# A change to a kernel

A Trainium2 kernel in raw Bass. Each change is traced through the code before it is run; then its result is given, and at the end why.

## The inputs

From the reference program:

~~~python
kernel_name = 'mk_dlrm_tower_d1_rec_r8_6a60c3'
~~~

The reference program's inputs, by name, type and shape:

~~~text
dense_ctx: float32 [512, 16]
ids: int32 [512, 39]
tbl_0: float32 [125000, 16]
tbl_1: float32 [1000, 16]
tbl_2: float32 [1000, 16]
tbl_3: float32 [1250, 16]
tbl_4: float32 [1250, 16]
tbl_5: float32 [1000, 16]
tbl_6: float32 [125000, 16]
tbl_7: float32 [125000, 16]
tbl_8: float32 [1250, 16]
tbl_9: float32 [1250, 16]
tbl_10: float32 [12500, 16]
tbl_11: float32 [1000, 16]
tbl_12: float32 [12500, 16]
tbl_13: float32 [125000, 16]
tbl_14: float32 [1250, 16]
tbl_15: float32 [1250, 16]
tbl_16: float32 [1000, 16]
tbl_17: float32 [1250, 16]
tbl_18: float32 [125000, 16]
tbl_19: float32 [1000, 16]
tbl_20: float32 [1000, 16]
tbl_21: float32 [1000, 16]
tbl_22: float32 [12500, 16]
tbl_23: float32 [1250, 16]
tbl_24: float32 [1250, 16]
tbl_25: float32 [1250, 16]
tbl_26: float32 [125000, 16]
tbl_27: float32 [1250, 16]
tbl_28: float32 [1000, 16]
tbl_29: float32 [125000, 16]
tbl_30: float32 [125000, 16]
tbl_31: float32 [12500, 16]
tbl_32: float32 [12500, 16]
tbl_33: float32 [1250, 16]
tbl_34: float32 [125000, 16]
tbl_35: float32 [1250, 16]
tbl_36: float32 [1000, 16]
tbl_37: float32 [1000, 16]
tbl_38: float32 [12500, 16]
W_top1: float32 [400, 512]
b_top1: float32 [512]
W_top2: float32 [512, 256]
b_top2: float32 [256]
W_top3: float32 [256, 1]
L0_rec_f0: float32 [1521, 128]
L0_rec_f1: float32 [4992, 128]
L0_rec_f2: float32 [4992, 128]
~~~

## The kernel

This version passes the check below.

~~~python
import numpy as np
import concourse.bass as bass
from concourse import mybir
from contextlib import ExitStack
B, F, D, M = 512, 39, 16, 128
P = 128
BLOCKS = B // P
TB = P // D
CHUNKS = 4
TILES = 4
CPOS = TILES * P
CB = TILES * TB
LO = 64
KX = LO + F
SH = 3
NT = 7
NSHIFT = (F + 1) // 2
PR = SH * F
FG = 4
NG = 10
ZF = TB * F
ZC = ZF + TB
PAD = 2 * TB
H1, H2 = 512, 256
DC = 16
def fields(g):
    return range(FG * g, min(FG * (g + 1), F))
ACT_GROUPS = [0, 2, 4, 6, 8, 9]
DVE_GROUPS = [1, 3, 5, 7]
NA, ND = len(ACT_GROUPS), len(DVE_GROUPS)
DVE_FIELDS = sum(len(fields(g)) for g in DVE_GROUPS)
POOL_GROUPS = 4
FOLDS = POOL_GROUPS
SUMS = 5
SLOTS = TILES * NG
Z_G = 3
SUM_G = {1: 0, 3: 1, 5: 2, 7: 3, 8: 4, 9: 5}
T_SLOT = {(2, 27): 0, (2, 36): 1, (2, 39): 2, (3, 6): 3}
X0T_SLOT = 9
REP_SLOT = 10
ROLL_SLOT = {11 + 5 * t // 2: t for t in range(NT)}
L0_SLOT = {15 + 5 * t // 2: t for t in range(NT)}
X1_SLOT = 32
EARLY = 9
def slots_back(k, n, back):
    return divmod(k * SLOTS + n - back, SLOTS)
def program(nc, ids, tables, w0a, w0b, w1, w2, wt1, bt1, wt2, bt2, wt3, ctx_t, sel_d, selt_d, ident_d, mask_d, out):
    f32 = mybir.dt.float32
    f32r = mybir.dt.float32r
    i32 = mybir.dt.int32
    ALU = mybir.AluOpType
    ACT = mybir.ActivationFunctionType
    AX = mybir.AxisListType
    stack = ExitStack()
    with stack:
        def sb(name, shape, dt=f32):
            return stack.enter_context(nc.sbuf_tensor(name, shape, dt))
        def pb(name):
            return stack.enter_context(nc.psum_tensor(name, [P, 512], f32))
        def sem(name):
            return stack.enter_context(nc.semaphore(name))
        w1h = sb("w1h", [P, F, M], f32r)
        w1l = sb("w1l", [P, F, M], f32r)
        w2s = sb("w2s", [P, F, M])
        z_all = sb("z_all", [P, F, PAD + B])
        w1raw = z_all[:, :, :].rearrange("p f b -> p (f b)")[:, 0:F * M]
        w0braw = z_all[0:PR, :, :].rearrange("p f b -> p (f b)")[:, F * M:F * M + NT * M]
        selraw = z_all[0:KX, :, :].rearrange("p f b -> p (f b)")[:, 7000:7000 + (NT + 1) * PR]
        seltraw = z_all[0:KX, :, :].rearrange("p f b -> p (f b)")[:, 8000:8000 + F + 1]
        w0s = sb("w0s", [PR, NT, M])
        x1h = sb("x1h", [P, 2, CPOS], f32r)
        x1l = sb("x1l", [P, 2, CPOS], f32r)
        xs = sb("xs", [P, P, D], f32r)
        sel = sb("sel", [KX, NT + 1, PR], f32r)
        selt = sb("selt", [KX, F + 1], f32r)
        ident = sb("ident", [P, P])
        mask = sb("mask", [P, TB])
        bdiag = sb("bdiag", [P, TILES, ZC])
        x0t = sb("x0t", [P, 2, TILES, F + 1])
        cur1 = sb("cur1", [P, TILES, M])
        acc = sb("acc", [P, 2, 2, M])
        fold = sb("fold", [P, 2, FG * M])
        out0 = sb("out0", [P, B])
        out1 = sb("out1", [P, PAD + B])
        idx = sb("idx", [P, F], i32)
        b1c = sb("b1c", [P, H1 // P])
        b2c = sb("b2c", [P, H2 // P])
        w3c = sb("w3c", [P, H2 // P])
        ctx_sb = sb("ctx_sb", [DC, B])
        yrow = sb("yrow", [1, B])
        arena = sb("arena", [P, 5744])
        prod = arena[:, 0:3072].rearrange("p (s f m) -> p s f m", s=NA, f=FG)
        rep = arena[0:PR, 3072:3584]
        z = arena[0:PR, 3584:5120].rearrange("p (s n) -> p s n", s=3)
        emb = arena[:, 5120:5120 + F * D].rearrange("p (f d) -> p f d", d=D)
        wt1_sb = arena[:, 0:2048].rearrange("p (k n) -> p k n", k=4)
        wt2_sb = arena[:, 2048:3072].rearrange("p (k n) -> p k n", k=4)
        h1 = arena[:, 3072:5120].rearrange("p (k n) -> p k n", k=4)
        out2 = arena[:, 5120:5632]
        h2 = fold
        ya = [pb("ya0"), pb("ya1")]
        yd = [pb("yd0"), pb("yd1")]
        roll = [pb("roll0"), pb("roll1")]
        c0 = pb("c0")
        misc = pb("misc")
        first_banks = [ya[0], yd[0], ya[1], yd[1]]
        idx_in = sem("idx_in")
        const_in = sem("const_in")
        w1_in = sem("w1_in")
        late_in = sem("late_in")
        mlp_in = sem("mlp_in")
        emb_in = sem("emb_in")
        out_done = sem("out_done")
        pads_zero = sem("pads_zero")
        startup = sem("startup")
        sel_ready = sem("sel_ready")
        w0_ready = sem("w0_ready")
        w1h_ready = sem("w1h_ready")
        w1l_ready = sem("w1l_ready")
        emb_used = sem("emb_used")
        t_start = sem("t_start")
        misc_full = sem("misc_full")
        misc_free = sem("misc_free")
        xs_hi = sem("xs_hi")
        xs_ready = sem("xs_ready")
        x0t_ready = sem("x0t_ready")
        rep_full = sem("rep_full")
        rep_ready = sem("rep_ready")
        roll_full = sem("roll_full")
        z_ready = sem("z_ready")
        l0_done = sem("l0_done")
        x1_hi = sem("x1_hi")
        x1_ready = sem("x1_ready")
        ya_full = sem("ya_full")
        yd_full = sem("yd_full")
        prod_ready = sem("prod_ready")
        acc_step = sem("acc_step")
        fold_step = sem("fold_step")
        bdiag_ready = sem("bdiag_ready")
        sum_step = sem("sum_step")
        cur1_ready = sem("cur1_ready")
        z_in = sem("z_in")
        o2_full = sem("o2_full")
        o2_ready = sem("o2_ready")
        h1_full = sem("h1_full")
        h1_ready = sem("h1_ready")
        h2_full = sem("h2_full")
        h2_ready = sem("h2_ready")
        y_full = sem("y_full")
        y_ready = sem("y_ready")
        block = stack.enter_context(nc.Block())
        def uses(last):
            order = []
            for k in range(CHUNKS):
                for n in range(SLOTS):
                    if n % NG == Z_G:
                        order.append(("z", k, n // NG))
                    if (k, n) in T_SLOT and not last:
                        order.append(("t", T_SLOT[k, n]))
                    if n == X0T_SLOT and not (last and k == CHUNKS - 1):
                        order.append(("x0t", k))
            return {what: n for n, what in enumerate(order)}
        USES = {False: uses(False), True: uses(True)}
        def misc_use(bt, last, *what):
            return bt * len(USES[False]) + (5 + USES[last][what])
        FLUSH = misc_use(BLOCKS - 1, True, "z", CHUNKS - 1, TILES - 1) + 1
        @block.sync
        def _(sp):
            sp.dma_start(idx[:], ids[0:P, :]).then_inc(idx_in, 16)
            sp.dma_start(selraw, sel_d).then_inc(const_in, 16)
            sp.dma_start(seltraw, selt_d).then_inc(const_in, 16)
            sp.dma_start(ident[:], ident_d).then_inc(const_in, 16)
            sp.dma_start(mask[:], mask_d).then_inc(const_in, 16)
            sp.dma_start(w0s[:].rearrange("p t m -> p (t m)"), w0a).then_inc(const_in, 16)
            sp.dma_start(w0braw, w0b).then_inc(const_in, 16)
            sp.dma_start(w1raw.rearrange("p (f m) -> p f m", m=M), w1.rearrange("(f g) m -> g f m", g=M)).then_inc(w1_in, 16)
            sp.dma_start(w2s[:], w2.rearrange("(f g) m -> g f m", g=M)).then_inc(late_in, 16)
            sp.dma_start(b1c[:], bt1).then_inc(late_in, 16)
            sp.dma_start(b2c[:], bt2).then_inc(late_in, 16)
            sp.dma_start(w3c[:], wt3).then_inc(late_in, 16)
            sp.dma_start(ctx_sb[:], ctx_t).then_inc(late_in, 16)
            with sp.Fori(0, BLOCKS - 1) as bt:
                sp.wait_ge(emb_in, bt * (16 * F) + 16 * F)
                sp.dma_start(idx[:], ids[bass.ds(bt * P + P, P), :]).then_inc(idx_in, 16)
            sp.wait_ge(cur1_ready, BLOCKS * 16 + 2)
            sp.wait_ge(x1_ready, BLOCKS * CHUNKS)
            sp.dma_start(wt1_sb[:, 0:3, :], wt1[0:3 * P, :].rearrange("(k p) n -> p k n", p=P)).then_inc(mlp_in, 16)
            sp.dma_start(wt1_sb[0:DC, 3, :], wt1[3 * P:3 * P + DC, :]).then_inc(mlp_in, 16)
            sp.dma_start(wt2_sb, wt2.rearrange("(k p) n -> p k n", p=P)).then_inc(mlp_in, 16)
            sp.wait_ge(y_ready, 1)
            sp.dma_start(out.rearrange("b o -> o b"), yrow[:]).then_inc(out_done, 16)
            sp.wait_ge(out_done, 16)
        @block.gpsimd
        def _(pool):
            def gather(f):
                nc.gpsimd.indirect_dma_start(emb[:, f, :], None, tables[f],
                                             bass.IndirectOffsetOnAxis(ap=idx[:, f:f + 1], axis=0)).then_inc(emb_in, 16)
            nc.gpsimd.memset(xs[32:LO, :, :].bitcast(f32), 0.0).then_inc(pads_zero, 1)
            pool.wait_ge(idx_in, 16)
            for f in range(F):
                gather(f)
            pool.wait_ge(idx_in, 32)
            pool.wait_ge(emb_used, 1)
            for f in range(EARLY):
                gather(f)
            def tile_sum(tau, q, extra):
                s = q % 2
                total = fold[:, s, :]
                base = (tau + 1) * FOLDS
                def group(j):
                    return prod[:, j, :, :].rearrange("p f m -> p (f m)")
                pool.wait_ge(prod_ready, tau * NA + 4)
                pool.wait_ge(cur1_ready, tau + 1)
                nc.gpsimd.tensor_tensor(total, group(0), group(1), ALU.add).then_inc(fold_step, 1)
                for j in range(2, POOL_GROUPS):
                    extra()
                    pool.wait_ge(prod_ready, tau * NA + j + 3)
                    pool.wait_ge(fold_step, base + j - 1)
                    nc.gpsimd.tensor_tensor(total, total, group(j), ALU.add).then_inc(fold_step, 1)
                extra()
                pool.wait_ge(fold_step, base + POOL_GROUPS - 1)
                nc.gpsimd.tensor_tensor(fold[:, s, 0:2 * M], fold[:, s, 0:2 * M], fold[:, s, 2 * M:4 * M],
                                        ALU.add).then_inc(fold_step, 1)
            def block_body(bt, following):
                rest = list(range(EARLY, F)) if following > 0 else []
                early = list(range(EARLY)) if following > 1 else []
                for t in range(CHUNKS * TILES):
                    if t == 13 and early:
                        pool.wait_ge(idx_in, bt * 16 + 48)
                        pool.wait_ge(emb_used, bt + 2)
                        rest = early
                    def extra():
                        if rest:
                            gather(rest.pop(0))
                    tile_sum(bt * 16 + t, t % TILES, extra)
            with pool.Fori(0, BLOCKS - 2) as bt:
                block_body(bt, 2)
            block_body(BLOCKS - 2, 1)
            block_body(BLOCKS - 1, 0)
        @block.scalar
        def _(act):
            act.sem_inc(misc_free, 1)
            act.sem_inc(prod_ready, 2)
            act.wait_ge(const_in, 16 * 6)
            nc.scalar.activation(sel[:].rearrange("p t r -> p (t r)"), selraw, ACT.Copy).then_inc(sel_ready, 1)
            nc.scalar.activation(selt[:], seltraw, ACT.Copy).then_inc(sel_ready, 1)
            act.wait_ge(w1_in, 16)
            nc.scalar.activation(w1h[:].rearrange("p f m -> p (f m)"), w1raw, ACT.Copy).then_inc(w1h_ready, 1)
            def t_hi(use, j, bank=misc):
                act.wait_ge(misc_full, use + 1)
                act.wait_ge(pads_zero, 1)
                nc.scalar.activation(xs[0:F, :, 4 * j:4 * j + 4], bank[0:F, :].rearrange("p (d b) -> p b d", d=4), ACT.Copy)\
                    .then_inc(xs_hi, 1)
            def x0t_out(c, par, use, first=False):
                act.wait_ge(misc_full, use + 1)
                if not first:
                    act.wait_ge(acc_step, c * (TILES * DVE_FIELDS) + (1 - TILES) * DVE_FIELDS)
                nc.scalar.activation(x0t[:, par, :, :].rearrange("p q f -> p (q f)"), misc[:, 0:TILES * (F + 1)],
                                     ACT.Copy).then_inc(x0t_ready, 1)
                act.wait_ge(x0t_ready, c + 1)
                act.sem_inc(misc_free, 1)
            def rep_out(c):
                act.wait_ge(rep_full, c + 1)
                act.wait_ge(z_ready, c * NT)
                nc.scalar.activation(rep, roll[0][0:PR, :], ACT.Copy).then_inc(rep_ready, 1)
            def x1_hi_out(c, par):
                act.wait_ge(l0_done, c * NT + NT)
                nc.scalar.activation(x1h[:, par, :], c0[:], ACT.Copy).then_inc(x1_hi, 1)
            def z_out(col, use, cnt):
                act.wait_ge(misc_full, use + 1)
                nc.scalar.activation(z_all[:, :, bass.ds(col, TB)].rearrange("p f b -> p b f"),
                                     misc[:, 0:ZF].rearrange("p (b f) -> p b f", f=F), ACT.Copy).then_inc(z_in, 1)
                nc.scalar.activation(out1[:, bass.ds(col, TB)], misc[:, ZF:ZC], ACT.Copy).then_inc(z_in, 1)
                act.wait_ge(z_in, cnt)
                act.sem_inc(misc_free, 1)
            def products(tau, k, q, j):
                g = ACT_GROUPS[j]
                n = tau * NA + j
                bank = ya[j % 2]
                act.wait_ge(ya_full, n + 1)
                if j < POOL_GROUPS:
                    act.wait_ge(fold_step, tau * FOLDS + max(j, 1))
                else:
                    act.wait_ge(sum_step, tau * SUMS + 2 * (j - POOL_GROUPS + 1))
                for i, f in enumerate(fields(g)):
                    last = nc.scalar.activation(prod[:, j, i, :], bank[:, i * M:(i + 1) * M], ACT.Copy,
                                                scale=x0t[:, k % 2, q, f:f + 1])
                last.then_inc(prod_ready, 1)
            for j in range(4):
                t_hi(j, j, first_banks[j])
            x0t_out(0, 0, 4, first=True)
            rep_out(0)
            x1_hi_out(0, 0)
            def block_body(bt, last):
                for k in range(CHUNKS):
                    ahead = not (last and k == CHUNKS - 1)
                    c = bt * CHUNKS + k
                    par = (k + 1) % 2
                    for n in range(SLOTS):
                        q, g = divmod(n, NG)
                        tau = bt * 16 + (k * TILES + q)
                        if g == Z_G + 1:
                            z_out(bt * P + (k * TILES + q) * TB, misc_use(bt, last, "z", k, q), tau * 2 + 2)
                        if not last and slots_back(k, n, 1) in T_SLOT:
                            j = T_SLOT[slots_back(k, n, 1)]
                            t_hi(misc_use(bt, last, "t", j), j)
                        if ahead and n == X0T_SLOT + 1:
                            x0t_out(c + 1, par, misc_use(bt, last, "x0t", k))
                        if ahead and n == REP_SLOT + 1:
                            rep_out(c + 1)
                        if ahead and n == X1_SLOT:
                            x1_hi_out(c + 1, par)
                        if g in ACT_GROUPS:
                            products(tau, k, q, ACT_GROUPS.index(g))
            with act.Fori(0, BLOCKS - 1) as bt:
                block_body(bt, False)
            block_body(BLOCKS - 1, True)
            for i in range(2):
                z_out(B + i * TB, FLUSH + i, 2 * (BLOCKS * 16 + 1 + i))
            act.wait_ge(late_in, 16 * 5)
            for i in range(H1 // P):
                act.wait_ge(h1_full, i + 1)
                nc.scalar.activation(h1[:, i, :], [ya[0], yd[0], ya[1], yd[1]][i][:], ACT.Relu, bias=b1c[:, i:i + 1])\
                    .then_inc(h1_ready, 1)
            for i in range(H2 // P):
                act.wait_ge(h2_full, i + 1)
                nc.scalar.activation(h2[:, i, :], roll[i][:], ACT.Relu, bias=b2c[:, i:i + 1]).then_inc(h2_ready, 1)
        @block.vector
        def _(dve):
            nc.vector.memset(cur1[:, 2:4, :], 0.0).then_inc(startup, 1)
            nc.vector.memset(acc[:, 1, :, :], 0.0).then_inc(startup, 1)
            nc.vector.memset(fold[:, 1, 0:2 * M], 0.0).then_inc(startup, 1)
            nc.vector.memset(bdiag[:, 2:4, :], 0.0).then_inc(startup, 1)
            nc.vector.memset(prod[:, 4:6, :, :], 0.0).then_inc(startup, 1)
            dve.wait_ge(startup, 5)
            dve.sem_inc(cur1_ready, 1)
            dve.sem_inc(fold_step, FOLDS)
            dve.sem_inc(acc_step, DVE_FIELDS)
            dve.sem_inc(bdiag_ready, 2)
            dve.wait_ge(const_in, 16 * 6)
            for q in range(TILES):
                nc.vector.tensor_copy(bdiag[:, q, ZF:ZC], mask[:]).then_inc(startup, 1)
            nc.vector.tensor_tensor(w0s[:].rearrange("p t m -> p (t m)"), w0s[:].rearrange("p t m -> p (t m)"), w0braw,
                                    ALU.add).then_inc(w0_ready, 1)
            dve.wait_ge(w1h_ready, 1)
            nc.vector.tensor_tensor(w1l[:].rearrange("p f m -> p (f m)"), w1raw,
                                    w1h[:].rearrange("p f m -> p (f m)").bitcast(f32), ALU.subtract).then_inc(w1l_ready, 1)
            def t_lo(n, j, bank=misc):
                dve.wait_ge(xs_hi, n)
                nc.vector.tensor_tensor(xs[LO:KX, :, 4 * j:4 * j + 4], bank[0:F, :].rearrange("p (d b) -> p b d", d=4),
                                        xs[0:F, :, 4 * j:4 * j + 4].bitcast(f32), ALU.subtract).then_inc(xs_ready, 1)
                dve.wait_ge(xs_ready, n)
                dve.sem_inc(misc_free, 1)
            def pair_products(c, t):
                dve.wait_ge(rep_ready, c + 1)
                dve.wait_ge(roll_full, c * NT + t + 1)
                if t >= 3:
                    dve.wait_ge(l0_done, c * NT + t - 2)
                nc.vector.tensor_tensor(z[:, t % 3, :], roll[(t + 1) % 2][0:PR, :], rep, ALU.mult).then_inc(z_ready, 1)
            def x1_lo_out(c, par, sample):
                dve.wait_ge(x1_hi, c + 1)
                nc.vector.tensor_tensor(x1l[:, par, :], c0[:], x1h[:, par, :].bitcast(f32), ALU.subtract)
                nc.vector.tensor_reduce(out0[:, bass.ds(sample, CB)], c0[:].rearrange("p (b d) -> p b d", d=D),
                                        AX.X, ALU.add).then_inc(x1_ready, 1)
            def add_up(tau, q, step):
                both = acc[:, q % 2, :, :].rearrange("p c m -> p (c m)")
                g4 = prod[:, 4, :, :].rearrange("p f m -> p (f m)")
                g5 = prod[:, 5, :, :].rearrange("p f m -> p (f m)")
                if step == 0:
                    dve.wait_ge(acc_step, (tau + 2) * DVE_FIELDS)
                    dve.wait_ge(prod_ready, tau * NA + 7)
                elif step == 2:
                    dve.wait_ge(prod_ready, tau * NA + 8)
                elif step == 4:
                    dve.wait_ge(fold_step, (tau + 2) * FOLDS)
                if step > 0:
                    dve.wait_ge(sum_step, (tau + 1) * SUMS + step)
                if step == 3:
                    nc.vector.tensor_tensor(both[:, 0:M], both[:, 0:M], g5[:, 2 * M:3 * M], ALU.add).then_inc(sum_step, 1)
                elif step < SUMS:
                    part = (g4[:, 0:2 * M], g4[:, 2 * M:4 * M], g5[:, 0:2 * M], None, fold[:, q % 2, 0:2 * M])[step]
                    nc.vector.tensor_tensor(both, both, part, ALU.add).then_inc(sum_step, 1)
                else:
                    nc.vector.tensor_tensor(cur1[:, q, :], both[:, 0:M], both[:, M:2 * M], ALU.add).then_inc(cur1_ready, 1)
            def make_bdiag(c, tau, k, q):
                dve.wait_ge(x0t_ready, c + 1)
                xt = x0t[:, k % 2, q, 0:F].unsqueeze(1).broadcast_to([P, TB, F])
                mk = mask[:].unsqueeze(2).broadcast_to([P, TB, F])
                nc.vector.tensor_tensor(bdiag[:, q, 0:ZF].rearrange("p (b f) -> p b f", f=F), xt, mk, ALU.mult)\
                    .then_inc(bdiag_ready, 1)
            def accumulate(tau, k, q, j):
                g = DVE_GROUPS[j]
                n = tau * ND + j
                bank = yd[j % 2]
                step = (tau + 1) * DVE_FIELDS + (fields(g)[0] - FG * (j + 1))
                dve.wait_ge(yd_full, n + 1)
                if j == 0:
                    dve.wait_ge(cur1_ready, tau + 1)
                for i, f in enumerate(fields(g)):
                    s = x0t[:, k % 2, q, f:f + 1]
                    y = bank[:, i * M:(i + 1) * M]
                    a = acc[:, q % 2, i % 2, :]
                    if j == 0 and i < 2:
                        last = nc.vector.tensor_scalar(a, y, s, None, ALU.mult)
                    else:
                        dve.wait_ge(acc_step, step + i - 1)
                        last = nc.vector.scalar_tensor_tensor(out=a, in0=y, scalar=s, in1=a, op0=ALU.mult, op1=ALU.add)
                    last.then_inc(acc_step, 1)
            for j in range(4):
                t_lo(j + 1, j, first_banks[j])
            for t in range(NT):
                pair_products(0, t)
            x1_lo_out(0, 0, 0)
            def block_body(bt, last):
                for k in range(CHUNKS):
                    ahead = not (last and k == CHUNKS - 1)
                    c = bt * CHUNKS + k
                    for n in range(SLOTS):
                        q, g = divmod(n, NG)
                        tau = bt * 16 + (k * TILES + q)
                        if g == 0:
                            dve.wait_ge(z_in, tau * 2)
                            make_bdiag(c, tau, k, q)
                        if not last and slots_back(k, n, 2) in T_SLOT:
                            j = T_SLOT[slots_back(k, n, 2)]
                            t_lo(bt * 4 + 4 + j + 1, j)
                        if ahead and n - 2 in ROLL_SLOT:
                            pair_products(c + 1, ROLL_SLOT[n - 2])
                        if ahead and n == X1_SLOT + 1:
                            x1_lo_out(c + 1, (k + 1) % 2, bt * P + (k + 1) * CB)
                        if g in DVE_GROUPS:
                            accumulate(tau, k, q, DVE_GROUPS.index(g))
                        if g in SUM_G:
                            add_up(tau - 1, (q - 1) % TILES, SUM_G[g])
            with dve.Fori(0, BLOCKS - 1) as bt:
                block_body(bt, False)
            block_body(BLOCKS - 1, True)
            for step in range(SUMS + 1):
                add_up(BLOCKS * 16 - 1, 3, step)
            dve.wait_ge(o2_full, 1)
            nc.vector.tensor_copy(out2, c0[:]).then_inc(o2_ready, 1)
            dve.wait_ge(y_full, 1)
            nc.vector.tensor_copy(yrow[:], misc[0:1, :]).then_inc(y_ready, 1)
        @block.tensor
        def _(pe):
            mm = nc.tensor.matmul
            def transpose_embeddings(j, bank):
                for i in range(4):
                    d = 4 * j + i
                    last = nc.tensor.transpose(bank[0:F, i * P:(i + 1) * P], emb[:, :, d], ident[:])
                last.then_inc(misc_full, 1)
            def x0t_mm(bt1, k, use):
                pe.wait_ge(xs_ready, bt1 * 4 + 4)
                pe.wait_ge(misc_free, use + 1)
                xv = xs[0:KX, :, :].rearrange("p b d -> p (b d)")
                for q in range(TILES):
                    last = mm(misc[:, q * (F + 1):(q + 1) * (F + 1)], xv[:, k * CPOS + q * P:k * CPOS + (q + 1) * P],
                              selt[:], start=True, stop=True)
                last.then_inc(misc_full, 1)
            def select_mm(bank, s, k):
                xv = xs[0:KX, :, :].rearrange("p b d -> p (b d)")
                return mm(bank[0:PR, :], sel[:, s, :], xv[:, k * CPOS:(k + 1) * CPOS], start=True, stop=True)
            def rep_mm(c, k):
                pe.wait_ge(z_ready, c * NT)
                select_mm(roll[0], NT, k).then_inc(rep_full, 1)
            def roll_mm(c, t, k):
                if t == 1:
                    pe.wait_ge(rep_ready, c + 1)
                if t >= 2:
                    pe.wait_ge(z_ready, c * NT + t - 1)
                select_mm(roll[(t + 1) % 2], t, k).then_inc(roll_full, 1)
            def l0_mm(c, t):
                if t == 0:
                    pe.wait_ge(x1_ready, c)
                pe.wait_ge(z_ready, c * NT + t + 1)
                mm(c0[:], w0s[:, t, :], z[:, t % 3, :], start=(t == 0), stop=(t == NT - 1)).then_inc(l0_done, 1)
            def l1_mm(tau, k, q, g):
                f0, nf = fields(g)[0], len(fields(g))
                par = k % 2
                hi = x1h[:, par, q * P:(q + 1) * P]
                lo = x1l[:, par, q * P:(q + 1) * P]
                wh = w1h[:, f0:f0 + nf, :].rearrange("p f m -> p (f m)")
                wl = w1l[:, f0:f0 + nf, :].rearrange("p f m -> p (f m)")
                if g in ACT_GROUPS:
                    j = ACT_GROUPS.index(g)
                    bank, full, n = ya[j % 2], ya_full, tau * NA + j
                    pe.wait_ge(prod_ready, n + 1)
                else:
                    j = DVE_GROUPS.index(g)
                    bank, full, n = yd[j % 2], yd_full, tau * ND + j
                    done = sum(len(fields(x)) for x in DVE_GROUPS[:j - 1]) if j else -len(fields(DVE_GROUPS[-1]))
                    pe.wait_ge(acc_step, (tau + 1) * DVE_FIELDS + done)
                o = bank[:, 0:nf * M]
                mm(o, hi, wh, start=True, stop=False)
                mm(o, hi, wl, start=False, stop=False)
                mm(o, lo, wh, start=False, stop=True).then_inc(full, 1)
            def z_mm(slot, q, use):
                pe.wait_ge(misc_free, use + 1)
                pe.wait_ge(bdiag_ready, slot + 1)
                pe.wait_ge(cur1_ready, slot + 1)
                mm(misc[:, 0:ZC], cur1[:, q, :], bdiag[:, q, :], start=True, stop=True).then_inc(misc_full, 1)
            pe.wait_ge(const_in, 16 * 6)
            pe.wait_ge(pads_zero, 1)
            pe.wait_ge(emb_in, 16 * F)
            for j in range(4):
                transpose_embeddings(j, first_banks[j])
            pe.wait_ge(misc_full, 4)
            pe.sem_inc(emb_used, 1)
            pe.wait_ge(sel_ready, 2)
            x0t_mm(0, 0, 4)
            rep_mm(0, 0)
            pe.wait_ge(w0_ready, 1)
            roll_mm(0, 0, 0)
            roll_mm(0, 1, 0)
            for t in range(NT):
                l0_mm(0, t)
                if t + 2 < NT:
                    roll_mm(0, t + 2, 0)
            pe.wait_ge(w1h_ready, 1)
            pe.wait_ge(w1l_ready, 1)
            pe.wait_ge(startup, 9)
            def block_body(bt, last):
                for k in range(CHUNKS):
                    ahead = not (last and k == CHUNKS - 1)
                    c = bt * CHUNKS + k
                    nk = (k + 1) % CHUNKS
                    nbt = bt + 1 if k == CHUNKS - 1 else bt
                    pe.wait_ge(x1_ready, c + 1)
                    for n in range(SLOTS):
                        q, g = divmod(n, NG)
                        tau = bt * 16 + (k * TILES + q)
                        if g == Z_G:
                            z_mm(tau, (q - 2) % TILES, misc_use(bt, last, "z", k, q))
                        if not last and (k, n) in T_SLOT:
                            j = T_SLOT[k, n]
                            if j == 0:
                                pe.wait_ge(emb_in, bt * (16 * F) + 32 * F)
                            pe.wait_ge(misc_free, misc_use(bt, last, "t", j) + 1)
                            pe.sem_inc(t_start, 1)
                            transpose_embeddings(j, misc)
                            if j == 3:
                                pe.wait_ge(misc_full, misc_use(bt, last, "t", j) + 1)
                                pe.sem_inc(emb_used, 1)
                        if ahead and n == X0T_SLOT:
                            x0t_mm(nbt, nk, misc_use(bt, last, "x0t", k))
                        if ahead and n == REP_SLOT:
                            rep_mm(c + 1, nk)
                        if ahead and n in ROLL_SLOT:
                            roll_mm(c + 1, ROLL_SLOT[n], nk)
                        if ahead and n in L0_SLOT:
                            l0_mm(c + 1, L0_SLOT[n])
                        l1_mm(tau, k, q, g)
            with pe.Fori(0, BLOCKS - 1) as bt:
                block_body(bt, False)
            block_body(BLOCKS - 1, True)
            for i in range(2):
                z_mm(BLOCKS * 16 + i, 2 + i, FLUSH + i)
            pe.wait_ge(late_in, 16 * 5)
            pe.wait_ge(z_in, 2 * (BLOCKS * 16 + 2))
            for f in range(F):
                last = mm(c0[:], w2s[:, f, :], z_all[:, f, PAD:], start=(f == 0), stop=(f == F - 1))
            last.then_inc(o2_full, 1)
            pe.wait_ge(mlp_in, 16 * 3)
            pe.wait_ge(acc_step, (BLOCKS * 16 + 1) * DVE_FIELDS)
            pe.wait_ge(prod_ready, BLOCKS * 16 * NA + 2)
            banks = [ya[0], yd[0], ya[1], yd[1]]
            for i in range(H1 // P):
                cols = slice(i * P, (i + 1) * P)
                mm(banks[i][:], wt1_sb[:, 0, cols], out0[:], start=True, stop=False)
                mm(banks[i][:], wt1_sb[:, 1, cols], out1[:, PAD:], start=False, stop=False)
                mm(banks[i][:], wt1_sb[0:DC, 3, cols], ctx_sb[:], start=False, stop=False)
            pe.wait_ge(o2_ready, 1)
            for i in range(H1 // P):
                cols = slice(i * P, (i + 1) * P)
                mm(banks[i][:], wt1_sb[:, 2, cols], out2, start=False, stop=True).then_inc(h1_full, 1)
            for kk in range(H1 // P):
                pe.wait_ge(h1_ready, kk + 1)
                for i in range(H2 // P):
                    last = mm(roll[i][:], wt2_sb[:, kk, i * P:(i + 1) * P], h1[:, kk, :], start=(kk == 0),
                              stop=(kk == H1 // P - 1))
                    if kk == H1 // P - 1:
                        last.then_inc(h2_full, 1)
            for kk in range(H2 // P):
                pe.wait_ge(h2_ready, kk + 1)
                last = mm(misc[0:1, :], w3c[:, kk:kk + 1], h2[:, kk, :], start=(kk == 0), stop=(kk == H2 // P - 1))
            last.then_inc(y_full, 1)
def pair_rows():
    f = np.arange(F)
    return [(f * F + (f + s) % F, ((f + s) % F) * F + f) for s in range(NSHIFT)]
def selections():
    s = np.zeros((KX, NT + 1, PR), np.float32)
    for t in range(NT + 1):
        for j in range(SH):
            shift = 0 if t == NT else SH * t + j
            if shift >= NSHIFT:
                continue
            for f in range(F):
                g = (f + shift) % F
                s[g, t, j * F + f] = s[LO + g, t, j * F + f] = 1.0
    return s
def kernel(**inputs):
    import concourse.bacc as _bacc
    from concourse.bass_utils import run_bass_kernel_spmd as _run
    a = {k: np.ascontiguousarray(v) for k, v in inputs.items()}
    w0 = a["L0_rec_f0"]
    w0a = np.zeros((PR, NT, M), w0.dtype)
    w0b = np.zeros((PR, NT, M), w0.dtype)
    for s, (ra, rb) in enumerate(pair_rows()):
        t, j = divmod(s, SH)
        w0a[j * F:(j + 1) * F, t] = w0[ra]
        if s:
            w0b[j * F:(j + 1) * F, t] = w0[rb]
    selt = np.zeros((KX, F + 1), np.float32)
    selt[np.arange(F), np.arange(F)] = selt[LO + np.arange(F), np.arange(F)] = 1.0
    mask = (np.arange(P)[:, None] // D == np.arange(TB)[None, :]).astype(np.float32)
    arrays = {"ids": a["ids"]}
    for f in range(F):
        arrays[f"tbl_{f}"] = a[f"tbl_{f}"]
    arrays.update(
        w0a=w0a.reshape(PR, NT * M), w0b=w0b.reshape(PR, NT * M), w1=a["L0_rec_f1"], w2=a["L0_rec_f2"],
        wt1=a["W_top1"], bt1=np.ascontiguousarray(a["b_top1"].reshape(-1, P).T),
        wt2=a["W_top2"], bt2=np.ascontiguousarray(a["b_top2"].reshape(-1, P).T),
        wt3=np.ascontiguousarray(a["W_top3"].reshape(-1, P).T), ctx_t=np.ascontiguousarray(a["dense_ctx"].T),
        sel=selections().reshape(KX, (NT + 1) * PR), selt=selt, ident=np.eye(P, dtype=np.float32), mask=mask)
    nc = _bacc.Bacc("TRN2", target_bir_lowering=False, num_devices=1)
    d = {k: nc.dram_tensor(f"in_{k}", v.shape, mybir.dt.from_np(v.dtype), kind="ExternalInput").ap()
         for k, v in arrays.items()}
    out = nc.dram_tensor("out_y", (B, 1), mybir.dt.float32, kind="ExternalOutput").ap()
    program(nc, d["ids"], [d[f"tbl_{f}"] for f in range(F)], d["w0a"], d["w0b"], d["w1"], d["w2"], d["wt1"], d["bt1"],
            d["wt2"], d["bt2"], d["wt3"], d["ctx_t"], d["sel"], d["selt"], d["ident"], d["mask"], out)
    r = _run(nc, [{f"in_{k}": v for k, v in arrays.items()}], core_ids=[0])
    return r.results[0]["out_y"]
~~~

## The check

Each version is built for the chip and then run in the instruction-level simulator with its race detector on. The run must end, and the outputs must be finite and agree with the reference within bounds. A version can fail by a data race, a semaphore race, a deadlock, NaN or inf, wrong values, a read of memory that it has not written, or a refusal by the build. The simulator fills memory that was never written with NaN and refuses most reads of bytes that still belong to an earlier tile. The race detector takes semaphore waits and drains, with what follows from them, as order. Queue order serves between TensorE's matmuls and transposes, except in the row-tile case below; on another engine it does not order a compute instruction's write after an earlier compute instruction's read, whatever the distance. It also counts as data races, when nothing orders them, two engines on one PSUM bank and 32-partition quadrant, reads included; two matmuls from different row tiles of one tiling mode into one bank and quadrant; and two Pool instructions in which different Q7 cores both read or both write the same 16 partitions, the cores being counted from each operand's start partition. A wait on an engine's compute instruction covers its earlier compute instructions. Most reads of SBUF or PSUM bytes last written under another tensor's name are refused, padding included.

## Change 1, to the kernel above

~~~diff
--- before.py
+++ after.py
@@ -25,8 +25,8 @@
 DC = 16
 def fields(g):
     return range(FG * g, min(FG * (g + 1), F))
-ACT_GROUPS = [0, 2, 4, 6, 8, 9]
-DVE_GROUPS = [1, 3, 5, 7]
+ACT_GROUPS = [0, 2, 4, 5, 7, 9]
+DVE_GROUPS = [1, 3, 6, 8]
 NA, ND = len(ACT_GROUPS), len(DVE_GROUPS)
 DVE_FIELDS = sum(len(fields(g)) for g in DVE_GROUPS)
 POOL_GROUPS = 4
@@ -34,14 +34,14 @@
 SUMS = 5
 SLOTS = TILES * NG
 Z_G = 3
-SUM_G = {1: 0, 3: 1, 5: 2, 7: 3, 8: 4, 9: 5}
-T_SLOT = {(2, 27): 0, (2, 36): 1, (2, 39): 2, (3, 6): 3}
+SUM_G = {1: 0, 3: 1, 4: 2, 6: 3, 8: 4, 9: 5}
+T_SLOT = {(2, 30): 0, (2, 32): 1, (2, 36): 2, (2, 38): 3}
 X0T_SLOT = 9
 REP_SLOT = 10
 ROLL_SLOT = {11 + 5 * t // 2: t for t in range(NT)}
-L0_SLOT = {15 + 5 * t // 2: t for t in range(NT)}
-X1_SLOT = 32
-EARLY = 9
+L0_SLOT = {17 + 5 * t // 2: t for t in range(NT)}
+X1_SLOT = 34
+EARLY = 16
 def slots_back(k, n, back):
     return divmod(k * SLOTS + n - back, SLOTS)
 def program(nc, ids, tables, w0a, w0b, w1, w2, wt1, bt1, wt2, bt2, wt3, ctx_t, sel_d, selt_d, ident_d, mask_d, out):
@@ -119,6 +119,8 @@
         w1l_ready = sem("w1l_ready")
         emb_used = sem("emb_used")
         t_start = sem("t_start")
+        gather_start = sem("gather_start")
+        t_full = sem("t_full")
         misc_full = sem("misc_full")
         misc_free = sem("misc_free")
         xs_hi = sem("xs_hi")
@@ -155,14 +157,12 @@
                 for n in range(SLOTS):
                     if n % NG == Z_G:
                         order.append(("z", k, n // NG))
-                    if (k, n) in T_SLOT and not last:
-                        order.append(("t", T_SLOT[k, n]))
                     if n == X0T_SLOT and not (last and k == CHUNKS - 1):
                         order.append(("x0t", k))
             return {what: n for n, what in enumerate(order)}
         USES = {False: uses(False), True: uses(True)}
         def misc_use(bt, last, *what):
-            return bt * len(USES[False]) + (5 + USES[last][what])
+            return bt * len(USES[False]) + (1 + USES[last][what])
         FLUSH = misc_use(BLOCKS - 1, True, "z", CHUNKS - 1, TILES - 1) + 1
         @block.sync
         def _(sp):
@@ -209,6 +209,7 @@
                 base = (tau + 1) * FOLDS
                 def group(j):
                     return prod[:, j, :, :].rearrange("p f m -> p (f m)")
+                extra()
                 pool.wait_ge(prod_ready, tau * NA + 4)
                 pool.wait_ge(cur1_ready, tau + 1)
                 nc.gpsimd.tensor_tensor(total, group(0), group(1), ALU.add).then_inc(fold_step, 1)
@@ -225,9 +226,10 @@
                 rest = list(range(EARLY, F)) if following > 0 else []
                 early = list(range(EARLY)) if following > 1 else []
                 for t in range(CHUNKS * TILES):
-                    if t == 13 and early:
+                    if t == 12 and early:
                         pool.wait_ge(idx_in, bt * 16 + 48)
                         pool.wait_ge(emb_used, bt + 2)
+                        pool.sem_inc(gather_start, 1)
                         rest = early
                     def extra():
                         if rest:
@@ -246,8 +248,8 @@
             nc.scalar.activation(selt[:], seltraw, ACT.Copy).then_inc(sel_ready, 1)
             act.wait_ge(w1_in, 16)
             nc.scalar.activation(w1h[:].rearrange("p f m -> p (f m)"), w1raw, ACT.Copy).then_inc(w1h_ready, 1)
-            def t_hi(use, j, bank=misc):
-                act.wait_ge(misc_full, use + 1)
+            def t_hi(n, j, bank):
+                act.wait_ge(t_full, n)
                 act.wait_ge(pads_zero, 1)
                 nc.scalar.activation(xs[0:F, :, 4 * j:4 * j + 4], bank[0:F, :].rearrange("p (d b) -> p b d", d=4), ACT.Copy)\
                     .then_inc(xs_hi, 1)
@@ -287,8 +289,8 @@
                                                 scale=x0t[:, k % 2, q, f:f + 1])
                 last.then_inc(prod_ready, 1)
             for j in range(4):
-                t_hi(j, j, first_banks[j])
-            x0t_out(0, 0, 4, first=True)
+                t_hi(j + 1, j, first_banks[j])
+            x0t_out(0, 0, 0, first=True)
             rep_out(0)
             x1_hi_out(0, 0)
             def block_body(bt, last):
@@ -303,7 +305,7 @@
                             z_out(bt * P + (k * TILES + q) * TB, misc_use(bt, last, "z", k, q), tau * 2 + 2)
                         if not last and slots_back(k, n, 1) in T_SLOT:
                             j = T_SLOT[slots_back(k, n, 1)]
-                            t_hi(misc_use(bt, last, "t", j), j)
+                            t_hi(bt * 4 + 4 + j + 1, j, roll[j % 2])
                         if ahead and n == X0T_SLOT + 1:
                             x0t_out(c + 1, par, misc_use(bt, last, "x0t", k))
                         if ahead and n == REP_SLOT + 1:
@@ -345,12 +347,10 @@
             dve.wait_ge(w1h_ready, 1)
             nc.vector.tensor_tensor(w1l[:].rearrange("p f m -> p (f m)"), w1raw,
                                     w1h[:].rearrange("p f m -> p (f m)").bitcast(f32), ALU.subtract).then_inc(w1l_ready, 1)
-            def t_lo(n, j, bank=misc):
+            def t_lo(n, j, bank):
                 dve.wait_ge(xs_hi, n)
                 nc.vector.tensor_tensor(xs[LO:KX, :, 4 * j:4 * j + 4], bank[0:F, :].rearrange("p (d b) -> p b d", d=4),
                                         xs[0:F, :, 4 * j:4 * j + 4].bitcast(f32), ALU.subtract).then_inc(xs_ready, 1)
-                dve.wait_ge(xs_ready, n)
-                dve.sem_inc(misc_free, 1)
             def pair_products(c, t):
                 dve.wait_ge(rep_ready, c + 1)
                 dve.wait_ge(roll_full, c * NT + t + 1)
@@ -423,9 +423,9 @@
                             make_bdiag(c, tau, k, q)
                         if not last and slots_back(k, n, 2) in T_SLOT:
                             j = T_SLOT[slots_back(k, n, 2)]
-                            t_lo(bt * 4 + 4 + j + 1, j)
-                        if ahead and n - 2 in ROLL_SLOT:
-                            pair_products(c + 1, ROLL_SLOT[n - 2])
+                            t_lo(bt * 4 + 4 + j + 1, j, roll[j % 2])
+                        if ahead and n - 1 in ROLL_SLOT:
+                            pair_products(c + 1, ROLL_SLOT[n - 1])
                         if ahead and n == X1_SLOT + 1:
                             x1_lo_out(c + 1, (k + 1) % 2, bt * P + (k + 1) * CB)
                         if g in DVE_GROUPS:
@@ -448,7 +448,7 @@
                 for i in range(4):
                     d = 4 * j + i
                     last = nc.tensor.transpose(bank[0:F, i * P:(i + 1) * P], emb[:, :, d], ident[:])
-                last.then_inc(misc_full, 1)
+                last.then_inc(t_full, 1)
             def x0t_mm(bt1, k, use):
                 pe.wait_ge(xs_ready, bt1 * 4 + 4)
                 pe.wait_ge(misc_free, use + 1)
@@ -504,10 +504,10 @@
             pe.wait_ge(emb_in, 16 * F)
             for j in range(4):
                 transpose_embeddings(j, first_banks[j])
-            pe.wait_ge(misc_full, 4)
+            pe.wait_ge(t_full, 4)
             pe.sem_inc(emb_used, 1)
             pe.wait_ge(sel_ready, 2)
-            x0t_mm(0, 0, 4)
+            x0t_mm(0, 0, 0)
             rep_mm(0, 0)
             pe.wait_ge(w0_ready, 1)
             roll_mm(0, 0, 0)
@@ -535,11 +535,13 @@
                             j = T_SLOT[k, n]
                             if j == 0:
                                 pe.wait_ge(emb_in, bt * (16 * F) + 32 * F)
-                            pe.wait_ge(misc_free, misc_use(bt, last, "t", j) + 1)
+                                pe.wait_ge(z_ready, c * NT + 2 * NT)
+                            elif j >= 2:
+                                pe.wait_ge(xs_ready, bt * 4 + 4 + j - 1)
                             pe.sem_inc(t_start, 1)
-                            transpose_embeddings(j, misc)
+                            transpose_embeddings(j, roll[j % 2])
                             if j == 3:
-                                pe.wait_ge(misc_full, misc_use(bt, last, "t", j) + 1)
+                                pe.wait_ge(t_full, bt * 4 + 8)
                                 pe.sem_inc(emb_used, 1)
                         if ahead and n == X0T_SLOT:
                             x0t_mm(nbt, nk, misc_use(bt, last, "x0t", k))
~~~

### Trace

1. The diff in order.
 - Group lists: ACT becomes [0,2,4,5,7,9] and DVE [1,3,6,8], which changes the use of `ya`, `yd`, `prod` and `acc`.
 - Slot tables: `SUM_G`, `T_SLOT` and `L0_SLOT` move, `X1_SLOT` goes to 34, and `EARLY` goes to 16.
 - New semaphores: `gather_start` and `t_full`.
 - `uses`/`misc_use`: the "t" uses leave bank `misc`, and the base is 1 instead of 5.
 - Pool: one more `extra()` per tile, and the early point moves to t == 12 with a `gather_start` increment.
 - ACT: `t_hi` waits on `t_full` and reads `roll[j % 2]`. The first `x0t_out` has use 0.
 - DVE: `t_lo` reads `roll[j % 2]` and loses its `xs_ready` wait and its `misc_free` increment. `pair_products` runs one slot after the roll.
 - PE: transposes go to `roll[j % 2]` and increment `t_full`, with new waits on `z_ready` and `xs_ready`.

2. Group counts. ACT has 6 groups: 0, 2, 4, 5, 7 with four fields each and 9 with three (36..38). DVE has 4 groups of four, so `DVE_FIELDS` = 16. `add_up` takes `g5[:, 2 * M:3 * M]` in step 3 as the third field of prod 5, which is group 9. The three-field group is still last, so the shapes match.

3. ACT product waits. For j=4 (group 7) `sum_step` must reach tau*5+2. DVE steps 0 and 1 sit at slots 1 and 3, ahead of slot 7. For j=5 (group 9) tau*5+4 is needed, and step 3 sits at slot 6. In order, provided DVE gets through slot 6.

4. Bank reuse by PE. `done = sum(len(fields(x)) for x in DVE_GROUPS[:j - 1]) if j else -len(...)` gives -4, 0, 4, 8 for j=0..3. For j=2, tau=0, PE waits for `acc_step` >= 16+4 = 20. That is group 1 finished, the last user of `yd[0]`. This formula sums lengths by position, so it follows the new list.

5. DVE accumulation waits. The unchanged line is `step = (tau + 1) * DVE_FIELDS + (fields(g)[0] - FG * (j + 1))`. Does its offset still equal the number of fields already accumulated in the tile?
 - j=0, g=1: 4-4 = 0. Done before: 0.
 - j=1, g=3: 12-8 = 4. Done before: 4.
 - j=2, g=6: 24-12 = 12. Done before: 8.
 - j=3, g=8: 32-16 = 16. Done before: 12.
 The old list gave 20-12 = 8 and 28-16 = 12 in the last two places. The formula holds only where g = 2j+1.

6. Values for tau=0. `dve.sem_inc(acc_step, DVE_FIELDS)` sets 16. Groups 1 and 3 add 4 each, giving 24. At slot 6, j=2, i=0, the test `j == 0 and i < 2` is false, so `dve.wait_ge(acc_step, step + i - 1)` runs with 16+12+0-1 = 27. The only increments of `acc_step` are the start-up one and `last.then_inc(acc_step, 1)`, both on DVE. The next ones come after this wait on the same queue. DVE therefore waits at 24 for 27 for ever.

7. Can something before that point also fail? At start-up the transposes go to `first_banks` and raise `t_full` to 4. `t_hi(j + 1, ...)` waits for 1..4, and `t_lo` follows on `xs_hi`. `x0t_mm(0, 0, 0)` waits for `xs_ready` 4 and `misc_free` 1, which ACT set. `x0t_out` with use 0 waits for `misc_full` 1 and raises `misc_free` to 2. The first `z_mm` has use 1 and needs 2. The `misc` ledger agrees, and every later increment now comes from ACT.

8. Start of tile 0. `z_mm` at slot 3 needs `bdiag_ready` 1 and `cur1_ready` 1, both set by start-up. DVE slot 1 runs group 1 and step 0 of `add_up(-1)`: `acc_step` >= 16 and `prod_ready` >= 1 both hold. Slot 3 runs group 3 and step 1. Slot 4 runs step 2 with `prod_ready` >= 2 and `sum_step` >= 2. All are met, so DVE does arrive at slot 6. PE reaches l1 of group 6, since group 1 has released `yd[0]`, and `yd_full` reaches 3.

9. Pool gathers. There are four `extra()` calls per tile. `rest` holds 23 gathers, issued in six tiles. The early 16 fit exactly into t = 12..15. `emb_used` bt+2 comes from PE at (2,38), tile 11, before t = 12. `gather_start` has no wait on it. Nothing is lost here.

10. Roll banks for the transposes. Does a transpose overwrite unread products? At (2,30) PE waits for `z_ready` >= c*NT + 2*NT. That is every pair of chunk c+1, whose rolls end at slot 26 and pairs at DVE slot 27. j=2 and j=3 wait for `xs_ready` bt*4+5 and bt*4+6, which is `t_lo` of j=0 and j=1 on the same bank. The next `rep_mm` at k=3, slot 10 follows `x0t_mm` at slot 9, whose wait is (bt+1)*4+4. The Trainium skill makes any two engines on one PSUM bank and quadrant collide, reads included; ACT's `t_hi` and DVE's `t_lo` of the same j on `roll` are separated by `xs_hi`, so no conflict arises between these two.

11. The z ring. Pair t=3 at DVE slot 19 needs l0 of t=0 at PE slot 17. l0 of t=6 at slot 32 needs the pair of slot 27, and `x1_hi_out` at ACT slot 34 follows it. This part would progress if reached.

12. Weighing. The wait in step 6 is certain on every schedule, because the awaited increments stand behind it on the only engine that issues them. Before it, start-up and slots 0..5 of tile 0 show no unordered pair. The other engines then stall: PE stops at group 1 of the next tile, if not sooner, since it needs `acc_step` 28. The forecast is a deadlock in DVE's `accumulate` for group 6 of the first tile.

Verdict before the run: it deadlocks (chance of passing: 2 in 100).

### Result

The version deadlocked.

~~~text
DeadlockException: Deadlock detected!
simulate(): machine quiescent with 15 timeline(s) still parked — deadlock:
  Core 0: DVE waits for an instruction of its own.
  The program has branches, so an instruction said to be still to come may never run.
  Core 0: DVE is stuck at I-3608 (TensorScalarPtr, kernel.py:407): acc_step (Sem132) is 24 and must be >= 27. DVE I-3549 (TensorScalarPtr, kernel.py:404) adds 1 on each pass of its loop, and DVE is stuck in that loop at I-3608; 511 more instructions would add to it.
  Core 0: ACT is stuck at I-1401 (Activation, kernel.py:288): sum_step (Sem135) is 3 and must be >= 4. DVE I-3569 (TensorTensor, kernel.py:382
~~~

## Trying a fix

Step 6 found this: DVE's group 6 wait has `acc_step` at 24 and asks for 27. ACT's `sum_step` of 3 against 4 follows, since step 3 of `add_up` stands behind it. The repair must count the fields of the preceding entries of `DVE_GROUPS`.

~~~diff
--- before.py
+++ after.py
@@ -393,5 +393,5 @@
                 n = tau * ND + j
                 bank = yd[j % 2]
-                step = (tau + 1) * DVE_FIELDS + (fields(g)[0] - FG * (j + 1))
+                step = (tau + 1) * DVE_FIELDS + sum(len(fields(x)) for x in DVE_GROUPS[:j])
                 dve.wait_ge(yd_full, n + 1)
                 if j == 0:
~~~

The offsets become 0, 4, 8 and 12, so group 6 of tile 0 waits for 16+8-1 = 23 and still covers the last write to the same `acc` half. No increment changes. The risk is a fault hidden behind the deadlock: the `roll` transposes, the gathers or the moved `L0_SLOT`. Their counts, followed into the next chunk and block, close, so a pass is likely. Chance of passing: 90 in 100.

The patched version passed the check.

The run confirms that the offset in `accumulate` was the only fault the check could find; the patched version was not run on a chip. The patch cures it: each wait again counts the field two back, the last write to the same `acc` half, and orders no more than the old list did. It gives up nothing of the change. PE's `done` already sums by position, so no other place needs it.

## Why change 1 failed

A wait of an engine on a semaphore that it alone increments may ask only for increments that it has already issued. The offset `fields(g)[0] - FG * (j + 1)` equals the fields done only where g = 2j+1, and `DVE_GROUPS = [1, 3, 5, 7]` kept to that. A chip would hang too: the code decides it, because no other engine increments `acc_step`.

The trace in hindsight. The verdict was right. Steps 5 and 6 decided it and hold, and the message gives the values of step 6. Its ACT line agrees with the proviso in step 3 that DVE must get through slot 6. The patched version passes with that one line altered, so what steps 7, 9, 10 and 11 concluded on the `misc` ledger, gathers, roll banks and z ring meets no objection in the simulator.

To carry over. When a list of group numbers is changed, recompute for each entry every semaphore target derived from the group number itself, and compare it with the increments actually made before it; a formula may fit only the old spacing.
